# A change to a kernel

A Trainium2 kernel in raw Bass. Each change is traced through the code before it is run; then its result is given, and at the end why.

## The inputs

From the reference program:

~~~python
kernel_name = 'mk_conv_seq_d2_conv_nchw512_9f2b76'
~~~

The reference program's inputs, by name, type and shape:

~~~text
x: float32 [8, 512, 128, 128]
L0_conv_w_down: float32 [256, 2, 3, 3]
L0_conv_w_conv: float32 [8, 2]
L0_conv_w_up: float32 [512]
L1_conv_Wq: float32 [64, 512]
L1_conv_Wk: float32 [64, 512]
L1_conv_Wv: float32 [512, 512]
L1_conv_out_bias: float32 [1, 512, 1]
L1_conv_gamma: float32 [1]
~~~

## The kernel

This version passes the check below. Parts that the changes do not touch are left out, as marked.

~~~python
import concourse.bass as bass
from concourse import mybir
from contextlib import ExitStack
F32 = mybir.dt.float32
ALU = mybir.AluOpType
ACT = mybir.ActivationFunctionType
AX = mybir.AxisListType
B, C, H, W = 8, 512, 128, 128
P = 128
T, S = 2, 2
TS = T * S
HD, WD = H // 2, W // 2
POS = HD * WD
NT = POS // P
K, N = 8, 2
ITERS = 10
EPS = 1e-6
UV, LOW = 64, 8
HW = H * W
BN = B * N
LOG2PI = 1.8378770664093453
CONST_COLS = [("ident", P), ("ones", P), ("dw8", LOW), ("dh_e", H), ("dw_e", W), ("p_sum", 1),
              ("p_row", UV), ("sel_mu", P), ("sel_ex", P), ("mask_x", BN), ("mask_x2", BN),
              ("mask_term", BN), ("block", BN), ("block_k", B), ("is_x2", 1), ("is_x", 1), ("own_rows", B * 2 * B), ("tie", K), ("before", K * K),
              ("pick0", T * K), ("rank", 1)]
CONST_AT, CONST_N = {}, 0
for _name, _width in CONST_COLS:
    CONST_AT[_name] = slice(CONST_N, CONST_N + _width)
    CONST_N += _width
class Chain:
    def __init__(self, eng, sem, start=0):
        self.eng, self.sem, self.n = eng, sem, start
    def link(self, ins):
        self.n = self.n + 1
        ins.then_inc(self.sem, 1)
        self.eng.wait_ge(self.sem, self.n)
FREE = 1
def start_free(eng, sems):
    for sem in sems:
# ... lines 40 to 51 left out
    def sb(self, name, shape):
        return self.ctx.enter_context(self.nc.sbuf_tensor(f"{self.name}_{name}", shape, F32))
    def ps(self, name, shape):
        return self.ctx.enter_context(self.nc.psum_tensor(f"{self.name}_{name}", shape, F32))
    def sem(self, name):
        self.sems.append(self.nc.alloc_semaphore(f"{self.name}_{name}"))
        return self.sems[-1]
# ... lines 59 to 65 left out
SLOTS = 4
# ... lines 67 to 71 left out
def first_pass(nc, x, w_down, p_cols, consts, cst, p_sb, xd, xps):
    xv = x.rearrange("b (t g s) h w -> (b t) g s (h w)", t=T, s=S)
    with Scope(nc, "first") as sc:
# ... lines 75 to 78 left out
        tp = [sc.ps(f"tp{i}", [P, 4, P]) for i in range(SLOTS)]
# ... lines 80 to 90 left out
        copied = [sc.sem(f"copied{i}") for i in range(SLOTS)]
        multiplied = [sc.sem(f"multiplied{i}") for i in range(SLOTS)]
        freq_done, freq_read = sc.sem("freq_done"), sc.sem("freq_read")
        ident = cst[:, CONST_AT["ident"]]
        quads = CH1 * QUADS
        with nc.Block() as block:
# ... lines 97 to 121 left out
            def _(dve):
                dve.wait_ge(top_zero, 1)
                start_free(dve, chunk_free)
                with dve.Fori(0, B) as b:
                    for t in range(T):
                        for c0 in range(0, CH1, 2):
                            i = b * T + t
                            base = (i * (CH1 // 2) + c0 // 2) * TAPS_LEFT
                            for n, (s, dh, dw) in enumerate(TAPS[1:]):
                                for c in (c0, c0 + 1):
# ... lines 132 to 138 left out
                                    nc.vector.scalar_tensor_tensor(
                                        out=acc[c][:, :, left:], in0=tap_window(xt[c], (s, dh, dw), OUT1),
                                        scalar=wd[:, t, k:k + 1], in1=acc[c][:, :, left:],
                                        op0=ALU.mult, op1=ALU.add).then_inc(tapped[c % 2], 1)
# ... lines 143 to 146 left out
            def _(act):
                start_free(act, [freq_read, *copied])
# ... lines 149 to 152 left out
                with act.Fori(0, B) as b:
                    for t in range(T):
                        i = b * T + t
                        for q in range(quads):
                            slot, c = q % SLOTS, q // QUADS
                            if q % QUADS == 0:
                                act.wait_ge(x_in[c], i * 16 + 16)
                                act.wait_ge(stored[c], i + FREE)
                                nc.scalar.activation(acc[c][:, :, :], tap_window(xt[c], TAPS[0], OUT1), ACT.Copy,
# ... lines 162 to 164 left out
                            nc.scalar.activation(xT[slot][:, :, :], tp[slot][:, :, :],
                                                 ACT.Copy).then_inc(copied[slot], 1)
                        act.wait_ge(freq_done, i + 1)
                        for s in range(S):
                            nc.scalar.activation(xps[:, i, s, :], freq_ps[s][:, 0:UV], ACT.Copy
                                                 ).then_inc(freq_read, 1)
            @block.tensor
            def _(pe):
# ... lines 173 to 176 left out
                with pe.Fori(0, B) as b:
                    for t in range(T):
                        i = b * T + t
                        def transpose(q):
                            c, s, r = q // QUADS, q % QUADS // (QUADS // 2), q % (QUADS // 2) * 4
                            slot = q % SLOTS
                            if q % QUADS == 0:
                                pe.wait_ge(x_in[c], i * 16 + 16)
                            pe.wait_ge(copied[slot], i * (quads // SLOTS) + q // SLOTS + FREE)
                            for n in range(4):
                                last = nc.tensor.transpose(tp[slot][:, n, :], xt[c][:, s, 1 + r + n, :], ident)
                            last.then_inc(transposed, 1)
                        def multiply(q):
# ... lines 190 to 193 left out
                            pe.wait_ge(copied[slot], i * (quads // SLOTS) + q // SLOTS + 1 + FREE)
# ... lines 195 to 209 left out
def cluster_pass(nc, cst, xd, ohn, oh_t, later):
    with Scope(nc, "cluster") as sc:
        xx = sc.sb("xx", [P, T, POS])
        xsT = sc.sb("xsT", [P, NT, T, P])
        gram = sc.sb("gram", [P, T, T * P])
        square = sc.sb("square", [P, POS])
        hi, lo, den, inv = (sc.sb(n, [P, T]) for n in ("hi", "lo", "den", "inv"))
        x2 = sc.sb("x2", [P, T])
        wt = sc.sb("wt", [P, T, K])
        prod, dist, near, score, oh = (sc.sb(n, [P, T, K]) for n in ("prod", "dist", "near", "score", "oh"))
        low, best = sc.sb("low", [P, T]), sc.sb("best", [P, T])
        count, rc, empty = sc.sb("count", [P, K]), sc.sb("rc", [P, K]), sc.sb("empty", [P, K])
        rep = sc.sb("rep", [P, T, B * 2, K])
        tp = [sc.ps(f"tp{i}", [P, 4, P]) for i in range(2)]
        gram_ps = [sc.ps(f"gram{t}", [P, 512]) for t in range(T)]
        dot_ps = sc.ps("dot", [P, 512])
        c2_ps = sc.ps("c2", [P, 512])
        cnt_ps = sc.ps("cnt", [P, 512])
        data_in = [sc.sem(f"data_in{t}") for t in range(T)]
        later_in = sc.sem("later_in")
        normal, squared, transposed, copied = (
            sc.sem(n) for n in ("normal", "squared", "transposed", "copied"))
        gram_made, gram_copied = sc.sem("gram_made"), sc.sem("gram_copied")
        dots, prods, c2s, labelled, counted, moved, chain_sem = (
# ... lines 234 to 240 stand in the diff
                for t in range(T):
                    sp.dma_start(xx[:, t, :], xd[0, t, :, :]).then_inc(data_in[t], 16)
                for dst, src in later:
                    sp.dma_start(dst, src).then_inc(later_in, 16)
                sp.wait_ge(later_in, len(later) * 16)
            @block.vector
# ... lines 247 to 260 stand in the diff
                dve.wait_ge(moved, 1)
                dve.wait_ge(squared, T)
                first = ch.n
                per = 13
                with dve.Fori(0, ITERS + 1) as i:
                    ch = Chain(dve, chain_sem, i * per + first)
                    dve.wait_ge(dots, i + 1)
                    dv = dot_ps[:, 0:T * K].rearrange("p (t k) -> p t k", t=T)
                    nc.vector.tensor_tensor(prod[:, :, :], wt[:, :, :], dv, ALU.mult).then_inc(prods, 1)
                    for t in range(T):
                        ch.link(nc.vector.tensor_scalar(dist[:, t, :], dv[:, t, :], -2.0, x2[:, t:t + 1],
                                                        ALU.mult, ALU.add))
                    dve.wait_ge(c2s, i + 1)
                    ch.link(nc.vector.tensor_tensor(dist[:, :, :], dist[:, :, :],
                                                    c2_ps[:, 0:K].unsqueeze(1).broadcast_to([P, T, K]), ALU.add))
                    ch.link(nc.vector.tensor_reduce(low[:, :], dist[:, :, :], AX.X, ALU.min))
                    ch.link(nc.vector.tensor_tensor(near[:, :, :], dist[:, :, :],
                                                    low[:, :].unsqueeze(2).broadcast_to([P, T, K]), ALU.is_le))
                    ch.link(nc.vector.tensor_tensor(
                        score[:, :, :], near[:, :, :],
                        cst[:, CONST_AT["tie"]].unsqueeze(1).broadcast_to([P, T, K]), ALU.mult))
                    ch.link(nc.vector.tensor_reduce(best[:, :], score[:, :, :], AX.X, ALU.max))
                    nc.vector.tensor_tensor(oh[:, :, :], score[:, :, :],
                                            best[:, :].unsqueeze(2).broadcast_to([P, T, K]),
# ... lines 285 to 288 left out
                    ch.link(nc.vector.reciprocal(rc[:, :], count[:, :]))
                    ch.link(nc.vector.tensor_scalar(empty[:, :], cnt_ps[:, 0:K], 0.0, None, ALU.is_equal))
                    ch.link(nc.vector.tensor_tensor(ohn[:, :, :], oh[:, :, :],
                                                    rc[:, :].unsqueeze(1).broadcast_to([P, T, K]), ALU.mult))
                    ch.link(nc.vector.tensor_tensor(wt[:, :, :], wt[:, :, :],
                                                    empty[:, :].unsqueeze(1).broadcast_to([P, T, K]), ALU.mult))
                    ch.link(nc.vector.tensor_tensor(wt[:, :, :], wt[:, :, :], ohn[:, :, :], ALU.add))
                    dve.sem_inc(moved, 1)
                for t in range(T):
                    nc.vector.tensor_copy(rep[:, t, :, :], oh[:, t, :].unsqueeze(1).broadcast_to([P, B * 2, K])
                                          ).then_inc(replicated, 1)
            @block.scalar
            def _(act):
                for t in range(T):
                    act.wait_ge(normal, t + 1)
                    if t:
# ... lines 305 to 314 stand in the diff
                for t in range(T):
                    act.wait_ge(rep_t, t + 1)
                    nc.scalar.activation(oh_t[:, t, :], tp[t][:, 0, :], ACT.Copy).then_inc(rep_copied, 1)
# ... lines 318 to 333 stand in the diff
                                                xsT[:, n, :, :].rearrange("p t g -> p (t g)"),
                                                start=n == 0, stop=n == NT - 1)
                    last.then_inc(gram_made, 1)
                pe.wait_ge(gram_copied, T)
                with pe.Fori(0, ITERS + 1) as i:
                    pe.wait_ge(moved, i + 1)
                    for t in range(T):
                        for t2 in range(T):
                            last = nc.tensor.matmul(dot_ps[:, t * K:(t + 1) * K], gram[:, t2, t * P:(t + 1) * P],
                                                    wt[:, t2, :], start=t2 == 0, stop=t2 == T - 1)
                    last.then_inc(dots, 1)
                    pe.wait_ge(prods, i + 1)
                    for t in range(T):
                        last = nc.tensor.matmul(c2_ps[:, 0:K], ones, prod[:, t, :], start=t == 0, stop=t == T - 1)
                    last.then_inc(c2s, 1)
                    pe.wait_ge(labelled, i + 1)
                    for t in range(T):
                        last = nc.tensor.matmul(cnt_ps[:, 0:K], ones, oh[:, t, :], start=t == 0, stop=t == T - 1)
                    last.then_inc(counted, 1)
                for t in range(T):
                    pe.wait_ge(replicated, t + 1)
                    nc.tensor.transpose(tp[t][:, 0, :], rep[:, t, :, :].rearrange("p a k -> p (a k)"),
                                        ident).then_inc(rep_t, 1)
MEAN_CHUNKS = POS // 512
MEAN_LEAD = MEAN_CHUNKS + 1
def average_pass(nc, cst, q_cols, xd, ohn, ft, xpu):
    with Scope(nc, "average") as sc:
        q_sb = sc.sb("q", [P, NT, UV])
# ... lines 362 to 364 left out
        tp = [sc.ps(f"tp{i}", [P, 4, P]) for i in range(SLOTS)]
# ... lines 366 to 372 left out
        copied = [sc.sem(f"copied{i}") for i in range(SLOTS)]
        multiplied = [sc.sem(f"multiplied{i}") for i in range(SLOTS)]
        ident = cst[:, CONST_AT["ident"]]
        per = NT // 4
        quads = T * per
# ... lines 378 to 380 left out
        with nc.Block() as block:
# ... lines 382 to 390 left out
            def _(pe):
# ... lines 392 to 394 left out
                with pe.Fori(0, B // 2) as h:
                    for a in range(2):
                        b = h * 2 + a
                        d = dbuf[a]
                        def transpose(q):
                            t, n0, slot = q // per, q % per * 4, q % SLOTS
                            if q % per == 0:
                                pe.wait_ge(d_in[a][t], h * 16 + 16)
                            pe.wait_ge(copied[slot], b * turns + q // SLOTS + FREE)
                            for n in range(4):
                                last = nc.tensor.transpose(tp[slot][:, n, :], d[t][:, (n0 + n) * P:(n0 + n + 1) * P],
                                                           ident)
                            last.then_inc(transposed, 1)
                        def multiply(q):
                            t, n0, slot = q // per, q % per * 4, q % SLOTS
                            if q == 0:
                                pe.wait_ge(freq_read[a], h + FREE)
                            pe.wait_ge(copied[slot], b * turns + q // SLOTS + 1 + FREE)
                            for n in range(4):
                                last = nc.tensor.matmul(freq_ps[a][:, t, :], dT[slot][:, n, :], q_sb[:, n0 + n, :],
                                                        start=n0 + n == 0, stop=n0 + n == NT - 1)
# ... lines 416 to 433 left out
            def _(act):
                start_free(act, [*freq_read, *copied])
                with act.Fori(0, B // 2) as h:
                    for a in range(2):
                        b = h * 2 + a
                        for q in range(quads):
# ... lines 440 to 442 left out
                            nc.scalar.activation(dT[slot][:, :, :], tp[slot][:, :, :], ACT.Copy
                                                 ).then_inc(copied[slot], 1)
                        act.wait_ge(multiplied[SLOTS - 1], b * turns + turns + FREE)
                        nc.scalar.activation(xpu[:, :, :].rearrange("p (b t) k -> p b t k", t=T)[:, b, :, :],
                                             freq_ps[a][:, :, :], ACT.Copy).then_inc(freq_read[a], 1)
            @block.vector
            def _(dve):
# ... lines 450 to 453 left out
                with dve.Fori(0, B // 2) as h:
                    for a in range(2):
                        b = h * 2 + a
                        dve.wait_ge(mean_made, b * MEAN_CHUNKS + MEAN_LEAD - MEAN_CHUNKS)
                        nc.vector.tensor_tensor(placed[a][:, :, :, :],
                                                ohn[:, :, :].unsqueeze(2).broadcast_to([P, T, 2 * B, K]),
                                                own[:, b, :].unsqueeze(1).unsqueeze(3).broadcast_to([P, T, 2 * B, K]),
                                                ALU.mult).then_inc(placed_made, 1)
                        for r in range(MEAN_CHUNKS):
                            dve.wait_ge(mean_made, b * MEAN_CHUNKS + r + 1 + MEAN_LEAD)
                            cols = slice(r * 512, (r + 1) * 512)
                            nc.vector.tensor_tensor(flat[:, cols], flat[:, cols], mean_ps[r % 2][:, :], ALU.add
                                                    ).then_inc(mean_taken[r % 2], 1)
CHUNKS_E = NT // 4
def mixture_pass(nc, cst, w_conv, w_up, ft, feat, oh_t, xps, xpu, coef):
    with Scope(nc, "mix") as sc:
        wc = sc.sb("wc", [K, N])
        wu = sc.sb("wu", [P, T, S])
        part = sc.sb("part", [P, UV])
        lift = [sc.sb(f"lift{i}", [P, 4, P]) for i in range(2)]
        diag = sc.sb("diag", [P, P])
        mean_c, square_c, var_c = (sc.sb(n, [P, 1]) for n in ("mean_c", "square_c", "var_c"))
        order, less, rank = sc.sb("order", [P, K, K]), sc.sb("less", [P, K, K]), sc.sb("rank", [P, K])
# ... lines 477 to 484 stand in the diff
        by_chunk = sc.sb("by_chunk", [P, 512])
        logit, resp = sc.sb("logit", [P, NT, BN]), sc.sb("resp", [P, NT, BN])
        top, tot, inv = (sc.sb(n, [P, NT, B]) for n in ("top", "tot", "inv"))
        mud, vard, muc = sc.sb("mud", [P, N]), sc.sb("vard", [P, N]), sc.sb("muc", [P, N])
        c0, c1, box0, box1, ya, yb, ye, y = (sc.sb(n, [P, 1]) for n in ("c0", "c1", "box0", "box1", "ya", "yb",
                                                                      "ye", "y"))
        low = sc.sb("low", [P, B * T, UV])
        ymat, one_gate = sc.sb("ymat", [P, B]), sc.sb("one_gate", [P, T, B])
        tp = [sc.ps(f"tp{i}", [P, 4, P]) for i in range(2)]
        a_ps, b_ps, l_ps, m_ps, n_ps, c_ps = (sc.ps(n, [P, 512]) for n in ("a", "b", "l", "m", "n", "c"))
        const_in, chain_sem = sc.sem("const_in"), sc.sem("chain")
        squared, spread_sum, spread_made, order_made, picked = (
            sc.sem(n) for n in ("squared", "spread_sum", "spread_made", "order_made", "picked"))
        transposed, copied, means, params, weights, logs, logged, terms, scores, shifted, exped, resps, moments, \
# ... lines 499 to 505 stand in the diff
        def k(name):
            return cst[:, CONST_AT[name]]
        groups = NT // 4
        with nc.Block() as block:
            @block.sync
            def _(sp):
                sp.dma_start(wc[:, :], w_conv).then_inc(const_in, 16)
                sp.dma_start(wu[:, :, :], w_up.rearrange("(t g s) -> g t s", t=T, s=S)).then_inc(const_in, 16)
            def parameters(pe, i):
                pe.wait_ge(ready, i + 1)
                nc.tensor.matmul(a_ps[:, 0:BN], k("sel_mu"), ms[:, :], start=True, stop=True)
                nc.tensor.matmul(b_ps[:, 0:BN], k("sel_ex"), ms[:, :], start=True, stop=True).then_inc(means, 1)
# ... lines 518 to 523 stand in the diff
            @block.tensor
            def _(pe):
                pe.wait_ge(const_in, 32)
                for n in range(groups):
                    pe.wait_ge(squared, n + 1)
                    if n >= 2:
                        pe.wait_ge(copied, n - 1)
                    for j in range(4):
                        last = nc.tensor.transpose(tp[n % 2][:, j, :], ft[:, 4 * n + j, :], k("ident"))
                    last.then_inc(transposed, 1)
                pe.wait_ge(spread_sum, 1)
                nc.tensor.matmul(m_ps[:, 0:P], k("ones"), diag[:, :], start=True, stop=True).then_inc(spread_made, 1)
                pe.wait_ge(order_made, 1)
                nc.tensor.matmul(c_ps[:, 0:N], ranked[:, :, :].rearrange("r a k -> r (a k)"), wc[:, :],
# ... lines 538 to 562 stand in the diff
                pe.wait_ge(y_made, 1)
                for t in range(T):
                    last = nc.tensor.matmul(l_ps[:, t * B:(t + 1) * B], oh_t[:, t, :], ymat[:, :],
                                            start=True, stop=True)
                last.then_inc(gated, 1)
            @block.scalar
            def _(act):
                for n in range(groups):
                    act.wait_ge(transposed, n + 1)
                    nc.scalar.activation(feat[:, 4 * n:4 * n + 4, :], tp[n % 2][:, :, :], ACT.Copy
                                         ).then_inc(copied, 1)
                with act.Fori(0, ITERS) as i:
                    act.wait_ge(params, i + 1)
                    nc.scalar.activation(lnv[:, :], var[:, :], ACT.Ln).then_inc(act_chain, 1)
                    nc.scalar.activation(lnw[:, :], wb[:, :], ACT.Ln).then_inc(logged, 1)
                    act.wait_ge(by_chunk_made, i + 1)
                    nc.scalar.activation(by_chunk[:, :], tp[0][:, :, :].rearrange("p j k -> p (j k)"), ACT.Copy
# ... lines 580 to 582 left out
                    act.wait_ge(rows_made, i + 1)
                    nc.scalar.activation(moment_rows[0:BN, :], c_ps[0:BN, 0:P], ACT.Copy
                                         ).then_inc(rows_copied, 1)
# ... lines 586 to 588 left out
            def _(dve):
                ch = Chain(dve, chain_sem)
                dve.wait_ge(const_in, 32)
                def row_sum(out):
                    ch.link(nc.vector.tensor_reduce(
                        part[:, :], ft[:, :, :].rearrange("p n (a c) -> p (n a) c", a=2), AX.X, ALU.add))
                    ch.link(nc.vector.tensor_reduce(out, part[:, :], AX.X, ALU.add))
                row_sum(mean_c[:, :])
                ch.link(nc.vector.tensor_scalar(mean_c[:, :], mean_c[:, :], 1.0 / POS, None, ALU.mult))
                ch.link(nc.vector.tensor_scalar(ft[:, :, :], ft[:, :, :], mean_c[:, 0:1], None, ALU.subtract))
                for n in range(groups):
                    rows = ft[:, 4 * n:4 * n + 4, :]
                    ch.link(nc.vector.tensor_scalar(lift[n % 2][:, :, :], rows, k("is_x2"), k("is_x"),
                                                    ALU.mult, ALU.add))
                    nc.vector.tensor_tensor(rows, rows, lift[n % 2][:, :, :], ALU.mult).then_inc(squared, 1)
                dve.wait_ge(squared, groups)
                row_sum(square_c[:, :])
                ch.link(nc.vector.tensor_scalar(diag[:, :], k("ident"), square_c[:, 0:1], None, ALU.mult))
# ... lines 607 to 612 left out
                mine = var0[:, :].unsqueeze(2).broadcast_to([P, K, K])
                other = var0[:, :].unsqueeze(1).broadcast_to([P, K, K])
# ... lines 615 to 617 left out
                                                k("before").rearrange("p (a c) -> p a c", a=K), ALU.mult))
                ch.link(nc.vector.tensor_tensor(less[:, :, :], less[:, :, :], order[:, :, :], ALU.add))
                ch.link(nc.vector.tensor_reduce(rank[:, :], less[:, :, :], AX.X, ALU.add))
                ch.link(nc.vector.tensor_scalar(ranked[:, :, :],
                                                rank[0:K, :].unsqueeze(1).broadcast_to([K, B * 2, K]),
                                                cst[0:K, CONST_AT["rank"]], None, ALU.is_equal))
                dve.sem_inc(order_made, 1)
                dve.wait_ge(picked, 1)
                ch.link(nc.vector.tensor_copy(wp[:, :], c_ps[:, 0:N]))
                msv = ms[:, :].rearrange("p (b n) -> p b n", n=N)
                for n, (tile, pos) in enumerate(((0, 0), (NT - 1, P - 1))):
                    ch.link(nc.vector.tensor_tensor(msv[:, :, n], ft[:, tile, pos:pos + 1].broadcast_to([P, B]),
                                                    var_c[:, 0:1].broadcast_to([P, B]), ALU.add))
                ch.link(nc.vector.memset(wb[:, :], 1.0 / N))
                ch.link(nc.vector.memset(wide[:, :], 0.0))
                ch.link(nc.vector.memset(moment_rows[:, :], 0.0))
# ... lines 634 to 651 stand in the diff
                    ch.link(nc.vector.tensor_tensor(quad[:, :], quad[:, :], lnv[:, :], ALU.add))
                    ch.link(nc.vector.tensor_tensor(term[:, :], quad[:, :], k("mask_term"), ALU.mult))
                    dve.sem_inc(terms, 1)
                    dve.wait_ge(logs, i + 1)
                    dve.wait_ge(logged, i + 1)
                    ch.link(nc.vector.scalar_tensor_tensor(out=cs[:, :], in0=lnw[:, :], scalar=-0.5 * K * LOG2PI,
                                                           in1=c_ps[:, 0:BN], op0=ALU.add, op1=ALU.add))
                    dve.wait_ge(scores, i + 1)
                    ch.link(nc.vector.tensor_tensor(logit[:, :, :],
                                                    l_ps[:, :].rearrange("p (n c) -> p n c", c=BN),
                                                    cs[:, :].unsqueeze(1).broadcast_to([P, NT, BN]), ALU.add))
                    ch.link(nc.vector.tensor_tensor(top[:, :, :], lv[:, :, :, 0], lv[:, :, :, 1], ALU.max))
                    ch.link(nc.vector.tensor_tensor(lv, lv, top[:, :, :].unsqueeze(3).broadcast_to([P, NT, B, N]),
                                                    ALU.subtract))
                    dve.sem_inc(shifted, 1)
                    dve.wait_ge(exped, i + 1)
                    ch.link(nc.vector.tensor_tensor(tot[:, :, :], lv[:, :, :, 0], lv[:, :, :, 1], ALU.add))
                    ch.link(nc.vector.reciprocal(inv[:, :, :], tot[:, :, :]))
# ... lines 670 to 678 stand in the diff
                    dve.wait_ge(moments, i + 1)
                    ch.link(nc.vector.tensor_tensor(ms[:, :], m_ps[:, 0:BN], rn[:, :], ALU.mult))
                    dve.sem_inc(ready, 1)
                ch = Chain(dve, chain_sem, ITERS * per + first)
                dve_parameters(dve, ch, ITERS)
                for src, dst in ((mu, mud), (var, vard)):
                    ch.link(nc.vector.tensor_tensor(w1[:, :], src[:, :], k("block"), ALU.mult))
                    ch.link(nc.vector.tensor_reduce(dst[:, :], w1[:, :].rearrange("p (b n) -> p n b", n=N),
                                                    AX.X, ALU.add))
                ch.link(nc.vector.tensor_scalar(muc[:, :], mud[:, :], mean_c[:, 0:1], None, ALU.add))
                ch.link(nc.vector.tensor_tensor(c0[:, :], vard[:, 0:1], vard[:, 1:2], ALU.is_le))
                ch.link(nc.vector.tensor_scalar(c1[:, :], c0[:, :], -1.0, 1.0, ALU.mult, ALU.add))
                for box, a, b in ((box0, c0, c1), (box1, c1, c0)):
                    ch.link(nc.vector.tensor_tensor(ya[:, :], muc[:, 0:1], a[:, :], ALU.mult))
                    ch.link(nc.vector.tensor_tensor(yb[:, :], muc[:, 1:2], b[:, :], ALU.mult))
                    ch.link(nc.vector.tensor_tensor(box[:, :], ya[:, :], yb[:, :], ALU.add))
                ch.link(nc.vector.tensor_tensor(ya[:, :], box0[:, :], wp[:, 0:1], ALU.mult))
                ch.link(nc.vector.tensor_tensor(yb[:, :], box1[:, :], wp[:, 1:2], ALU.mult))
                ch.link(nc.vector.tensor_tensor(yb[:, :], ya[:, :], yb[:, :], ALU.add))
                dve.sem_inc(sig_in, 1)
                dve.wait_ge(sig, 1)
                ch.link(nc.vector.tensor_scalar(ye[:, :], ye[:, :], 1.0, None, ALU.add))
                ch.link(nc.vector.reciprocal(y[:, :], ye[:, :]))
# ... lines 702 to 704 left out
                ch.link(nc.vector.tensor_scalar(one_gate[:, :, :].rearrange("p t b -> p (t b)"), l_ps[:, 0:T * B],
                                                1.0, None, ALU.add))
                for t in range(T):
                    ch.link(nc.vector.tensor_tensor(
                        coef[:, :, t, :], one_gate[:, t, :].unsqueeze(2).broadcast_to([P, B, S]),
                        wu[:, t, :].unsqueeze(1).broadcast_to([P, B, S]), ALU.mult))
                cv = coef[:, :, :, :].rearrange("p b t s -> p (b t) s")
                for s in range(S):
                    ch.link(nc.vector.tensor_tensor(low[:, :, :], xpu[:, :, :],
                                                    cv[:, :, s].unsqueeze(2).broadcast_to([P, B * T, UV]), ALU.mult))
                    ch.link(nc.vector.tensor_tensor(xps[:, :, s, :], xps[:, :, s, :], low[:, :, :], ALU.add))
ROWS2 = 8
CH2 = H // ROWS2
DROWS = ROWS2 // 2
# ... lines 719 to 734 left out
def second_pass(nc, x, cst, p_sb, r_sb, inter, wqk_sb, wv_sb, vx, gam, xd, xps, coef, out):
    xv = x.rearrange("b (t g s) h w -> b t g s (h w)", t=T, s=S)
    ov = out.rearrange("b (t g s) h w -> b t g s (h w)", t=T, s=S)
    with Scope(nc, "second") as sc:
# ... lines 739 to 751 left out
        rk, den, rr = sc.sb("rk", [P, H]), sc.sb("den", [P, H]), sc.sb("rr", [P, H])
        pk = [sc.sb(f"pk{i}", [P, H // PIECES, UV]) for i in range(PKBUF)]
        a_sb, a_free, mx = sc.sb("a", [UV, UV]), sc.sb("a_free", [UV, UV]), sc.sb("mx", [UV, P])
        ms = sc.sb("ms", [UV, H])
# ... lines 756 to 758 left out
        tp = [sc.ps(f"tp{i}", [P, 4, P]) for i in range(2)]
# ... lines 760 to 765 left out
        copied = [sc.sem(f"copied{i}") for i in range(2)]
# ... lines 767 to 774 left out
        def k(name, rows=P):
            return cst[0:rows, CONST_AT[name]]
# ... lines 777 to 779 left out
        hi, lo = slice(UV, P), slice(0, UV)
# ... lines 781 to 790 left out
        with nc.Block() as block:
            @block.sync
            def _(sp):
                def load_rows(b, m):
# ... lines 795 to 799 left out
                    at = first - (n * DROWS - 1)
# ... lines 801 to 805 left out
                    sp.dma_start(dd[slot][:, :, at:at + last - first, :].rearrange("g t h w -> g t (h w)"),
# ... lines 807 to 839 left out
            def _(pe):
# ... lines 841 to 886 left out
                def values(q):
                    pe.wait_ge(mx_made, q + 1)
                    nc.tensor.matmul(st[:, 0:C], mx[:, :], vx[0:UV, :], start=True, stop=True)
                    nc.tensor.matmul(st[:, 512:512 + H], k("dw_e", UV), ms[:, :], start=True, stop=True)
# ... lines 891 to 912 left out
                def fill(b, u, n):
# ... lines 914 to 918 left out
                    pe.wait_ge(copied[slot], b * CH2 * FILLS + m * FILLS + (a * FILLS + n) // 2 + FREE)
                    for i in range(TS if n < PAIRS else PAIRS):
# ... lines 921 to 926 left out
                        last = nc.tensor.transpose(tp[slot][:, i, :], src.rearrange("p h w -> p (h w)"), k("ident"))
                    last.then_inc(transposed, 1)
                def multiply(b, u, n):
                    m, a = chunk_of(u), u % 2
                    if n == 0:
                        pe.wait_ge(copied[0], b * CH2 * FILLS + m * FILLS + (a * FILLS + FILLS + 1) // 2 + FREE)
                        pe.wait_ge(copied[1], b * CH2 * FILLS + m * FILLS + (a * FILLS + FILLS) // 2 + FREE)
# ... lines 934 to 952 left out
            def _(act):
                start_free(act, copied)
                act.sem_inc(scaled, CHUNK_LEAD)
                def stage(q, u):
                    if u == 2:
                        act.wait_ge(qk_made, q + 1)
                        nc.scalar.activation(qk[:, :, :].rearrange("p a k -> p (a k)"), st[0:UV, 0:2 * UV], ACT.Copy)
                        nc.scalar.activation(vx[0:UV, :], st[0:UV, 512:1024], ACT.Copy).then_inc(qk_copied, 1)
                    elif u == 4:
                        act.wait_ge(g_made, q + 1)
                        nc.scalar.activation(grams[:, 0:3, :].rearrange("p a k -> p (a k)"), st[0:UV, 0:3 * UV],
                                             ACT.Copy).then_inc(g_copied, 1)
# ... lines 965 to 967 left out
                    elif u == 24:
                        act.wait_ge(pk_used, q * PIECES + PIECES)
                        nc.scalar.activation(a_sb[:, :], st[0:UV, 0:UV], ACT.Copy).then_inc(a_copied, 1)
                    elif u == 30:
                        act.wait_ge(v_made, q + 1)
                        nc.scalar.activation(vt[:, :], st[:, 0:C], ACT.Copy, scale=gam[:, 0:1]).then_inc(vt_made, 1)
# ... lines 974 to 984 left out
                def copy(b, u, more):
# ... lines 986 to 989 left out
                    if u % UNITS < 2:
                        act.wait_ge(vt_made, b + u // UNITS + 1)
                        for rows, e in ((lo, 0), (hi, 1)):
                            nc.scalar.activation(left[a][rows, e:HALF:2, :, :].rearrange("p h n g -> p h (n g)"),
                                                 vt[rows, :].unsqueeze(1).broadcast_to([UV, PAIRS, C]), ACT.Copy)
                    for n in range(FILLS):
                        slot = (a * FILLS + n) % 2
                        act.wait_ge(transposed, (b * CH2 + m) * 2 * FILLS + a * FILLS + n + 1 + FILL_LEAD)
                        if n < PAIRS:
                            nc.scalar.activation(left[a][lo, 2 * n + 1, :, :], tp[slot][lo, :, :], ACT.Copy)
                            nc.scalar.activation(left[a][hi, 2 * n, :, :], tp[slot][hi, :, :], ACT.Copy
                                                 ).then_inc(copied[slot], 1)
                        else:
                            nc.scalar.activation(right[a][lo, 0:HALF:2, :], tp[slot][lo, 0:PAIRS, :], ACT.Copy)
                            nc.scalar.activation(right[a][hi, 1:HALF:2, :], tp[slot][hi, 0:PAIRS, :], ACT.Copy
                                                 ).then_inc(copied[slot], 1)
# ... lines 1006 to 1020 left out
            def _(dve):
# ... lines 1022 to 1024 left out
                for i in range(2):
                    for rows, e in ((hi, 0), (lo, 1)):
                        nc.vector.tensor_copy(right[i][rows, e:HALF:2, :],
                                              inter[rows, 0:W].unsqueeze(1).broadcast_to([UV, PAIRS, W])
                                              ).then_inc(set_up, 1)
                dve.wait_ge(set_up, SET_UP)
                def take_rows(q, n):
                    rows = slice(n % 2 * H // 2, (n % 2 + 1) * H // 2)
                    dve.wait_ge(half_made, q * 4 + n + 1)
                    nc.vector.tensor_tensor(
                        m1[:, :, :], st[0:UV, 0:half].rearrange("p (h v) -> p h v", v=LOW),
                        k("dh_e", UV)[:, rows].unsqueeze(2).broadcast_to([UV, H // 2, LOW]), ALU.mult
                    ).then_inc(half_taken, 1)
                def take_columns(q, n, ch):
                    rows = slice(n % 2 * H // 2, (n % 2 + 1) * H // 2)
# ... lines 1040 to 1042 left out
                    ch.link(nc.vector.tensor_tensor(
                        work[:, :, :], st[:, half:2 * half].rearrange("p (h v) -> p h v", v=LOW),
                        k("dw8").unsqueeze(1).broadcast_to([P, H // 2, LOW]), ALU.mult))
                    nc.vector.tensor_reduce(lam2[:, n // 2, rows], work[:, :, :], AX.X, ALU.add
                                            ).then_inc(lam2_made, 1)
                def over_lam(q, e):
                    rows = slice(e * rows_pk, (e + 1) * rows_pk)
                    if e >= PKBUF:
                        dve.wait_ge(pk_used, q * PIECES + e - PKBUF + 1)
                    nc.vector.tensor_tensor(pk[e % PKBUF][:, :, :], p_sb[:, rows, :],
                                            rk[:, rows].unsqueeze(2).broadcast_to([P, rows_pk, UV]),
                                            ALU.mult).then_inc(pk_made, 1)
                def stage(b, ahead, u, ch):
# ... lines 1056 to 1068 left out
                    elif 15 <= u < 15 + PIECES // 2:
                        if u == 15:
                            dve.wait_ge(root_made, q + 1)
                            ch.link(nc.vector.reciprocal(rk[:, :], lam[:, 1, :]))
                        over_lam(q, 2 * (u - 15))
                        over_lam(q, 2 * (u - 15) + 1)
                    elif u == 24:
                        dve.wait_ge(a_copied, q + 1)
                        nc.vector.scalar_tensor_tensor(out=a_free[:, :], in0=k("p_row", UV), scalar=a_sb[:, 0:1],
                                                       in1=a_sb[:, :], op0=ALU.mult, op1=ALU.add
                                                       ).then_inc(a_freed, 1)
                    elif u == 26:
                        dve.wait_ge(m_made, q + 1)
                        nc.vector.tensor_copy(mx[:, :].rearrange("p (e k) -> p e k", e=2),
                                              st[0:UV, 512:512 + UV].unsqueeze(1).broadcast_to([UV, 2, UV]))
                        nc.vector.tensor_scalar(ms[:, :], k("dh_e", UV), st[0:UV, 512 + UV:512 + UV + 1], float(P),
                                                ALU.mult, ALU.mult).then_inc(mx_made, 1)
                    elif u == FACTORS:
                        dve.wait_ge(v_made, q + 1)
                        ch.link(nc.vector.scalar_tensor_tensor(out=den[:, :], in0=lam[:, 0, :], scalar=float(HW),
                                                               in1=st[:, 512:512 + H], op0=ALU.mult, op1=ALU.add))
# ... lines 1090 to 1092 left out
                        ch.link(nc.vector.reciprocal(rr[:, :], den[:, :]))
                        dve.sem_inc(factors_made, 1)
                def weight(b, m, part_n):
# ... lines 1096 to 1106 left out
                    last = nc.vector.tensor_tensor(
                        (mid[c], part)[r][:, :, :, :].rearrange("p t (i e) w -> p t i e w", e=2)[:, :, :, 1 - e, :],
                        dd[c][:, :, e + r:e + r + DROWS, :],
                        row_w[:, 2 * e + r, n * DROWS:(n + 1) * DROWS].unsqueeze(1).unsqueeze(3)
                        .broadcast_to([P, T, DROWS, WD]), ALU.mult)
                    if part_n == 3:
                        last.then_inc(weighted, 1)
                def interpolate(b, m):
                    c = m % 2
                    dve.wait_ge(weighted, b * CH2 + m + 1 + CHUNK_LEAD)
                    nc.vector.tensor_tensor(mid[c][:, :, :, :], mid[c][:, :, :, :], part[:, :, :, :], ALU.add
                                            ).then_inc(interpolated, 1)
                def frequencies(b, m):
                    c, n = m % 2, m % CH2
                    dve.wait_ge(transposed, (b * CH2 + m) * 2 * FILLS - 2 * FILLS + FILL_LEAD)
                    rows = slice(n * ROWS2, (n + 1) * ROWS2)
                    nc.vector.tensor_tensor(zt[c][:, :, :], p_sb[:, rows, :],
                                            rr[:, rows].unsqueeze(2).broadcast_to([P, ROWS2, UV]),
                                            ALU.mult).then_inc(zt_made, 1)
                def add(b, u, n):
# ... lines 1127 to 1130 left out
                    nc.vector.tensor_tensor(xt[i][:, n // S, n % S, :, :], ob[n][:, :, :],
                                            xt[i][:, n // S, n % S, :, :], ALU.add).then_inc(added[n], 1)
# ... lines 1133 to 1146 left out
                def step(b, u, more):
# ... lines 1148 to 1150 left out
                    for n in range(BANKS):
                        add(b, u, n)
# ... lines 1153 to 1161 left out
def program(nc, x, w_down, w_conv, w_up, wqk, wv, bias, gamma, consts, p_cols, q_cols, r_cols, inter_cols, out):
    xd = nc.dram_tensor("downsampled", (B, T, P, POS), F32, kind="Internal").ap()
    with Scope(nc, "all") as sc:
# ... lines 1165 to 1174 left out
        later = [(inter[:, :], inter_cols), (r_sb[:, :], r_cols), (wqk_sb[:, :, :], wqk), (wv_sb[:, :, :], wv),
                 (vx[UV:UV + 1, :], bias),
                 (gam[:, :], gamma.rearrange("(a b) -> a b", b=1).broadcast_to([P, 1]))]
        with Scope(nc, "gates") as sg:
# ... lines 1179 to 1182 left out
            ft = sg.sb("ft", [P, NT, P])
            average_pass(nc, cst, q_cols, xd, ohn, ft, xpu)
            feat = sg.sb("feat", [P, NT, P])
            mixture_pass(nc, cst, w_conv, w_up, ft, feat, oh_t, xps, xpu, coef)
        second_pass(nc, x, cst, p_sb, r_sb, inter, wqk_sb, wv_sb, vx, gam, xd, xps, coef, out)
def shape_constants():
# ... lines 1189 to 1205 left out
    q = (du[:, None, :, None] * du[None, :, None, :]).astype(f).reshape(NT, P, UV)
    q_cols = q.transpose(1, 0, 2).reshape(P, NT * UV)
# ... lines 1208 to 1219 left out
    col_b = np.arange(BN) // N
# ... lines 1221 to 1223 left out
    wide = {
        "ident": np.eye(P), "ones": np.ones((P, P)),
        "sel_mu": row[:, None] == (rb * 16 + rk)[None, :], "sel_ex": row[:, None] == (rb * 16 + 8 + rk)[None, :],
        "mask_x": block * (rf == 0)[:, None], "mask_x2": -0.5 * block * (rf == 1)[:, None],
# ... lines 1228 to 1230 left out
        "before": np.tile((np.arange(K)[None, :] < np.arange(K)[:, None]).reshape(1, -1), (P, 1)),
        "pick0": (row[:, None, None] + P * np.arange(T)[None, :, None] == picks[None, None, :]).reshape(P, T * K),
        "dw8": d, "dh_e": np.concatenate([np.repeat(d.T, LOW, 0)] * 2), "dw_e": np.concatenate([d.T] * (P // LOW)),
        "p_sum": np.concatenate([p_sum.reshape(UV, 1) / HW, np.ones((P - UV, 1))]),
# ... lines 1235 to 1262 left out
~~~

## The check

Each version is built for the chip and then run in the instruction-level simulator with its race detector on. The run must end, and the outputs must be finite and agree with the reference within bounds. A version can fail by a data race, a semaphore race, a deadlock, NaN or inf, wrong values, a read of memory that it has not written, or a refusal by the build. The simulator fills memory that was never written with NaN and refuses most reads of bytes that still belong to an earlier tile.

## Change 1, to the kernel above

~~~diff
--- before.py
+++ after.py
@@ -234,7 +234,7 @@
             sc.sem(n) for n in ("dots", "prods", "c2s", "labelled", "counted", "moved", "chain"))
         replicated, rep_t, rep_copied = sc.sem("replicated"), sc.sem("rep_t"), sc.sem("rep_copied")
         ident, ones = cst[:, CONST_AT["ident"]], cst[:, CONST_AT["ones"]]
-        groups = NT // 2
+        groups = NT // 4
         with nc.Block() as block:
             @block.sync
             def _(sp):
@@ -247,14 +247,14 @@
             def _(dve):
                 ch = Chain(dve, chain_sem)
                 for t in range(T):
+                    col = slice(t, t + 1)
                     dve.wait_ge(data_in[t], 16)
-                    ch.link(nc.vector.tensor_reduce(hi[:, t:t + 1], xx[:, t, :], AX.X, ALU.max))
-                    ch.link(nc.vector.tensor_reduce(lo[:, t:t + 1], xx[:, t, :], AX.X, ALU.min))
-                ch.link(nc.vector.tensor_tensor(den[:, :], hi[:, :], lo[:, :], ALU.subtract))
-                ch.link(nc.vector.tensor_scalar(den[:, :], den[:, :], 1e-12, None, ALU.max))
-                ch.link(nc.vector.reciprocal(inv[:, :], den[:, :]))
-                for t in range(T):
-                    nc.vector.tensor_scalar(xx[:, t, :], xx[:, t, :], lo[:, t:t + 1], inv[:, t:t + 1],
+                    nc.vector.tensor_reduce(hi[:, col], xx[:, t, :], AX.X, ALU.max)
+                    ch.link(nc.vector.tensor_reduce(lo[:, col], xx[:, t, :], AX.X, ALU.min))
+                    ch.link(nc.vector.tensor_tensor(den[:, col], hi[:, col], lo[:, col], ALU.subtract))
+                    ch.link(nc.vector.tensor_scalar(den[:, col], den[:, col], 1e-12, None, ALU.max))
+                    ch.link(nc.vector.reciprocal(inv[:, col], den[:, col]))
+                    nc.vector.tensor_scalar(xx[:, t, :], xx[:, t, :], lo[:, col], inv[:, col],
                                             ALU.subtract, ALU.mult).then_inc(normal, 1)
                 nc.vector.tensor_copy(wt[:, :, :].rearrange("p t k -> p (t k)"),
                                       cst[:, CONST_AT["pick0"]]).then_inc(moved, 1)
@@ -305,10 +305,10 @@
                         act.wait_ge(squared, t)
                     nc.scalar.activation(square[:, :], xx[:, t, :], ACT.Square,
                                          accum_out=x2[:, t:t + 1]).then_inc(squared, 1)
-                for n in range(groups):
-                    act.wait_ge(transposed, n + 1)
-                    nc.scalar.activation(xsT[:, 2 * n:2 * n + 2, :, :].rearrange("p a t g -> p (a t) g"),
-                                         tp[n % 2][:, :, :], ACT.Copy).then_inc(copied, 1)
+                    for n in range(groups):
+                        act.wait_ge(transposed, t * groups + n + 1)
+                        nc.scalar.activation(xsT[:, 4 * n:4 * n + 4, t, :], tp[n % 2][:, :, :], ACT.Copy
+                                             ).then_inc(copied, 1)
                 for t in range(T):
                     act.wait_ge(gram_made, t + 1)
                     nc.scalar.activation(gram[:, t, :], gram_ps[t][:, 0:T * P], ACT.Copy).then_inc(gram_copied, 1)
@@ -318,16 +318,16 @@
                 act.wait_ge(rep_copied, T)
             @block.tensor
             def _(pe):
-                pe.wait_ge(normal, T)
-                for n in range(groups):
-                    if n >= 2:
-                        pe.wait_ge(copied, n - 1)
-                    for a in range(2):
-                        for t in range(T):
-                            at = (2 * n + a) * P
-                            last = nc.tensor.transpose(tp[n % 2][:, 2 * a + t, :], xx[:, t, at:at + P], ident)
-                    last.then_inc(transposed, 1)
-                pe.wait_ge(copied, groups)
+                for t in range(T):
+                    pe.wait_ge(normal, t + 1)
+                    for n in range(groups):
+                        if t or n >= 2:
+                            pe.wait_ge(copied, t * groups + n - 1)
+                        for a in range(4):
+                            at = (4 * n + a) * P
+                            last = nc.tensor.transpose(tp[n % 2][:, a, :], xx[:, t, at:at + P], ident)
+                        last.then_inc(transposed, 1)
+                pe.wait_ge(copied, T * groups)
                 for t in range(T):
                     for n in range(NT):
                         last = nc.tensor.matmul(gram_ps[t][:, 0:T * P], xsT[:, n, t, :],
@@ -477,8 +477,8 @@
         var0 = sc.sb("var0", [P, K])
         ranked = sc.sb("ranked", [K, B * 2, K])
         wp = sc.sb("wp", [P, N])
-        ms, mu, mu2, var, iv, quad, lnv, w1, w2, wmat, term, lnw, wb, cs, rs, rn = (
-            sc.sb(n, [P, BN]) for n in ("ms", "mu", "mu2", "var", "iv", "quad", "lnv", "w1", "w2", "wmat", "term",
+        ms, mu, mu2, var, iv, quad, lnv, w1, w2, mu_x, term, lnw, wb, cs, rs, rn = (
+            sc.sb(n, [P, BN]) for n in ("ms", "mu", "mu2", "var", "iv", "quad", "lnv", "w1", "w2", "mu_x", "term",
                                         "lnw", "wb", "cs", "rs", "rn"))
         wide = sc.sb("wide", [P, CHUNKS_E * (P + BN)])
         moment_rows = sc.sb("moment_rows", [P, P])
@@ -499,7 +499,7 @@
             masses, ready = (sc.sem(n) for n in ("transposed", "copied", "means", "params", "weights", "logs",
                                                  "logged", "terms", "scores", "shifted", "exped", "resps",
                                                  "moments", "masses", "ready"))
-        rows_made, rows_copied = sc.sem("rows_made"), sc.sem("rows_copied")
+        rows_made, rows_copied, resps_summed = (sc.sem(n) for n in ("rows_made", "rows_copied", "resps_summed"))
         by_chunk_made, by_chunk_copied = sc.sem("by_chunk_made"), sc.sem("by_chunk_copied")
         gated, sig, sig_in = sc.sem("gated"), sc.sem("sig"), sc.sem("sig_in")
         y_made, act_chain = sc.sem("y_made"), sc.sem("act_chain")
@@ -518,6 +518,7 @@
             def dve_parameters(dve, ch, i):
                 dve.wait_ge(means, i + 1)
                 ch.link(nc.vector.tensor_copy(mu[:, :], a_ps[:, 0:BN]))
+                nc.vector.tensor_tensor(mu_x[:, :], mu[:, :], k("mask_x"), ALU.mult)
                 ch.link(nc.vector.tensor_tensor(mu2[:, :], mu[:, :], mu[:, :], ALU.mult))
                 ch.link(nc.vector.tensor_tensor(var[:, :], b_ps[:, 0:BN], mu2[:, :], ALU.subtract))
                 ch.link(nc.vector.tensor_scalar(var[:, :], var[:, :], EPS, EPS, ALU.add, ALU.max))
@@ -538,25 +539,26 @@
                                  start=True, stop=True).then_inc(picked, 1)
                 with pe.Fori(0, ITERS) as i:
                     parameters(pe, i)
-                    pe.wait_ge(terms, i + 1)
-                    nc.tensor.matmul(c_ps[:, 0:BN], k("ones"), term[:, :], start=True, stop=True).then_inc(logs, 1)
                     pe.wait_ge(weights, i + 1)
                     for r in range(CHUNKS_E):
                         last = nc.tensor.matmul(tp[0][:, :, :].rearrange("p j k -> p (j k)"), wide[:, r * P:(r + 1) * P],
                                                 ft[:, 4 * r:4 * r + 4, :].rearrange("p n k -> p (n k)"),
                                                 start=r == 0, stop=r == CHUNKS_E - 1)
                     last.then_inc(by_chunk_made, 1)
+                    pe.wait_ge(terms, i + 1)
+                    nc.tensor.matmul(c_ps[:, 0:BN], k("ones"), term[:, :], start=True, stop=True).then_inc(logs, 1)
                     pe.wait_ge(by_chunk_copied, i + 1)
                     for j in range(4):
                         last = nc.tensor.transpose(l_ps[:, j * P:(j + 1) * P], by_chunk[:, j * P:(j + 1) * P],
                                                    k("ident"))
                     last.then_inc(scores, 1)
                     pe.wait_ge(resps, i + 1)
-                    nc.tensor.matmul(n_ps[:, 0:BN], k("ones"), rs[:, :], start=True, stop=True).then_inc(masses, 1)
                     for n in range(NT):
                         last = nc.tensor.matmul(c_ps[0:BN, 0:P], resp[:, n % 4 * CHUNKS_E + n // 4, :],
                                                 feat[:, n, :], start=n == 0, stop=n == NT - 1)
                     last.then_inc(rows_made, 1)
+                    pe.wait_ge(resps_summed, i + 1)
+                    nc.tensor.matmul(n_ps[:, 0:BN], k("ones"), rs[:, :], start=True, stop=True).then_inc(masses, 1)
                     pe.wait_ge(rows_copied, i + 1)
                     nc.tensor.transpose(m_ps[:, 0:P], moment_rows[:, :], k("ident")).then_inc(moments, 1)
                 parameters(pe, ITERS)
@@ -634,18 +636,17 @@
                 dve.sem_inc(ready, 1)
                 first = ch.n
                 lv = logit[:, :, :].rearrange("p n (b c) -> p n b c", c=N)
-                per = 22
+                per = 19
                 with dve.Fori(0, ITERS) as i:
                     ch = Chain(dve, chain_sem, i * per + first)
                     dve_parameters(dve, ch, i)
                     dve.sem_inc(params, 1)
                     ch.link(nc.vector.reciprocal(iv[:, :], var[:, :]))
-                    ch.link(nc.vector.tensor_tensor(w1[:, :], mu[:, :], iv[:, :], ALU.mult))
+                    nc.vector.tensor_tensor(w1[:, :], mu_x[:, :], iv[:, :], ALU.mult)
                     ch.link(nc.vector.tensor_tensor(w2[:, :], iv[:, :], k("mask_x2"), ALU.mult))
-                    ch.link(nc.vector.tensor_tensor(wmat[:, :], w1[:, :], k("mask_x"), ALU.mult))
                     nc.vector.tensor_tensor(
                         wide[:, :].rearrange("p (r c) -> p r c", c=P + BN)[:, :, 0:BN],
-                        wmat[:, :].unsqueeze(1).broadcast_to([P, CHUNKS_E, BN]),
+                        w1[:, :].unsqueeze(1).broadcast_to([P, CHUNKS_E, BN]),
                         w2[:, :].unsqueeze(1).broadcast_to([P, CHUNKS_E, BN]), ALU.add).then_inc(weights, 1)
                     ch.link(nc.vector.tensor_tensor(quad[:, :], mu2[:, :], iv[:, :], ALU.mult))
                     dve.wait_ge(act_chain, i + 1)
@@ -670,9 +671,9 @@
                     ch.link(nc.vector.tensor_tensor(
                         resp[:, :, :].rearrange("p n (b c) -> p n b c", c=N), lv,
                         inv[:, :, :].unsqueeze(3).broadcast_to([P, NT, B, N]), ALU.mult))
-                    ch.link(nc.vector.tensor_reduce(rs[:, :], resp[:, :, :].rearrange("p n c -> p c n"),
-                                                    AX.X, ALU.add))
                     dve.sem_inc(resps, 1)
+                    nc.vector.tensor_reduce(rs[:, :], resp[:, :, :].rearrange("p n c -> p c n"),
+                                            AX.X, ALU.add).then_inc(resps_summed, 1)
                     dve.wait_ge(masses, i + 1)
                     ch.link(nc.vector.reciprocal(rn[:, :], n_ps[:, 0:BN]))
                     ch.link(nc.vector.tensor_scalar(wb[:, :], n_ps[:, 0:BN], 1.0 / POS, None, ALU.mult))
~~~

### Trace

1. The diff, in order.
 - Cluster: `groups` goes from NT//2 = 16 to NT//4 = 8 (NT = 4096/128 = 32).
 - Cluster DVE: hi, lo, den, inv and the normalisation run per column t; the `hi` reduce loses its link.
 - Cluster ACT: the `xsT` copies move inside the t loop, four position tiles of one t each; `transposed` and `copied` now reach 16.
 - Cluster PE: the transposes follow the same t, n order over tp[0] and tp[1].
 - Mixture tiles: `wmat` becomes `mu_x`, shape [P, BN]. A new semaphore `resps_summed` appears.
 - `dve_parameters`: an unlinked write of `mu_x`.
 - Mixture PE: the `by_chunk` matmuls into tp[0] move ahead of the `terms` wait; the `masses` matmul moves after the rows matmuls.
 - Mixture DVE: `per` goes from 22 to 19; w1 and rs lose links; the `wmat` op goes.

2. Cluster DVE. Is `hi` finished when `den` reads it? The `lo` reduce is issued after it on VectorE and carries the increment that `ch.link` waits for. The Trainium skill's PSUM page describes VectorE's queue as strict FIFO, and an increment attached to an engine instruction fires on that instruction's completion, so the wait after `lo` covers `hi`. The links number 4 per t, 8 in all; `first = ch.n` takes up the 8, and `per = 13` in that loop is untouched. The in-place write of xx[:, t, :] follows the waits for both reduces. For t = 1 it touches other bytes than the xx[:, 0, :] that ACT and PE are reading.

3. Cluster PE and ACT. For t = 0, n = 0 and 1 there is no wait, and tp[0], tp[1] are fresh. At n = 2, `copied` >= 1 covers group 0. At n = 7, `copied` >= 6 covers group 5, the last user of tp[1]. At t = 1, n = 0, `copied` >= 7 covers group 6 in tp[0]; at n = 1, >= 8 covers group 7; at n = 7, >= 14 covers group 13. ACT waits `t * groups + n + 1`, which is 1 to 16, matching one increment per group. The final wait is 16 of 16. The slice `xsT[:, 4 * n:4 * n + 4, t, :]` is [P, 4, P], equal to tp's shape, and tiles 0..31 are all written for both t.

4. Could the cluster block stick? DVE waits `squared` >= 2. ACT gives the second Square after eight copies of t = 0, which need PE's eight groups of t = 0, which need `normal` >= 1. DVE issues both normalisations before its wait on `squared`, so that chain moves.

5. `mu_x` and w1. `mu_x` reads mu after the mu link, and is covered by the following mu2 link. w1 reads `mu_x` after the iv link; w1 itself is covered by the w2 link before `wide` reads both. The mask now multiplies before iv instead of after, which gives the same product for a 0/1 mask. The extra call with ITERS writes `mu_x` that nothing reads. The tail's w1 writes come many links after the last `wide`.

6. `per`. Links in one trip: mu, mu2, var, var again (4); iv, w2 (6); quad (7); quad plus lnv, term (9); cs (10); logit, top, subtract (13); tot, inv, resp (16); rn, wb (18); ms (19). The constant 19 fits.

7. `rs` and `resps`. `resps` is raised after the resp link, and the rows matmuls read only resp and feat. `resps_summed` is attached to the rs reduce, and PE waits for it before `rs[:, :]` is the moving operand. rs is rewritten a trip later, after DVE has waited on `masses`. c_ps: DVE's cs read ends before `resps`, and the next trip's logs matmul comes after PE's `rows_copied` wait.

8. The moved matmuls write tp[0]. Who used tp[0] last? In trip 0 it is the feat prologue: PE transposes group n into `tp[n % 2]` and ACT copies it into feat. PE's waits there are `pe.wait_ge(copied, n - 1)` for n = 2..7, so the largest is `copied` >= 6, covering groups 0..5. Group 6 lies in tp[0], and its ACT copy raises `copied` to 7. PE never waits for 7 in the printed code.

9. Does another wait order ACT's copy of group 6 before the first `by_chunk` matmul? Before it PE waits `spread_sum`, `order_made`, `ready` >= 1 and `weights` >= 1, all raised by DVE. The printed DVE lines up to `weights` wait on const_in, squared, picked and means: a DMA, DVE itself and PE. None comes from ACT. In trip 0 DVE's first printed wait on ACT is `dve.wait_ge(act_chain, i + 1)`, which stands after `weights` and before `terms`. Lines 607 to 612 and 615 to 617 are left out and are not guessed at.

10. What did the removed order supply? With `pe.wait_ge(terms, i + 1)` first, PE was behind DVE's `act_chain` wait, hence behind ACT's Ln, which ACT's FIFO puts behind all eight feat copies. Now `weights` alone releases PE. A slow ACT may still be reading tp[0] for group 6 while PE writes the same whole 2 KiB bank with start=True. Engines are unsynchronised, and the Trainium skill's PSUM page states that a TensorE write and a ScalarE read of one bank and quadrant at once is a collision that the hardware does not arbitrate.

11. Later trips. From trip 1 on, PE has passed `by_chunk_copied` >= i, so tp[0] is free then. feat is first read by the rows matmuls, still after `terms`, hence after `act_chain` and ACT's copies. The fault is confined to trip 0.

12. Weighing. The cluster rewrite, the counts and the rs split hold. One unordered pair remains: ACT's read of tp[0] for feat group 6 against PE's first `by_chunk` matmul. The DVE work between probably leaves ACT ample time, so values would likely be right, but no printed semaphore orders the pair, and a race detector should report it. A left-out wait in DVE's prologue is the only way out. The forecast is a data race in the mixture pass.

Verdict before the run: it fails with a data race (chance of passing: 12 in 100).

### Result

The version failed with a data race.

~~~text
PsumBankConflict: PSUM bank conflict (core 0): PE WRITE(mix_tp0) and the earlier Activation READ(mix_tp0) both use PSUM bank 0, partitions 0-31, and nothing orders them: the earlier instruction is Activation instruction #1285 and engine PE is only synchronized with Activation instructions through #1284.
Prior Instruction I-4238 : ACT Activation wait:S[mix_transposed]>=7 out=[dt.float32@gates_feat_set+3072:[[4096, 128], [1, 512]]] in=[dt.float32@mix_tp0_set:[[512, 128], [1, 512]], 0, 1, 0] func=ActivationFunctionType.Copy  update:S[mix_copied]++1
Current Instruction I-4163 :  PE Matmult wait:S[mix_weights]>=R[PE_tmp_4157] out=[dt.float32@mix_tp0_set:[[512, 128], [1, 512]]] in=[dt.float32@gates_ft_set:[[4096, 128], [1, 512]], dt.float32@mix_wide_set:[[1152, 128], [1, 128]]] start_tensor_calc=True stop_tensor_calc=False tile_size=(128, 128) tile_position=(0, 0) 
~~~

## Trying a fix

Step 8 found this fault. Activation #1285 waits `mix_transposed` >= 7 and writes `gates_feat` at 3072 = 6 * 512, so it copies group 6; #1284 is group 5, PE's `copied` >= 6. PE needs `copied` >= 7 before the loop; 8 also frees tp[1].

~~~diff
--- before.py
+++ after.py
@@ -538,4 +538,5 @@
                 nc.tensor.matmul(c_ps[:, 0:N], ranked[:, :, :].rearrange("r a k -> r (a k)"), wc[:, :],
                                  start=True, stop=True).then_inc(picked, 1)
+                pe.wait_ge(copied, groups)
                 with pe.Fori(0, ITERS) as i:
                     parameters(pe, i)
~~~

All eight feat copies on ACT now precede the first `by_chunk` matmul; later trips are held by `by_chunk_copied`. ACT raises `copied` exactly `groups` = 8 times, needing only transposes that PE issued earlier, so the wait cannot stick. The reordered `masses` and `logs` matmuls, `per` = 19 and the unlinked `mu_x`, w1 and rs writes check out on the printed lines. What remains is a fault in later code that the first stop hid. Chance of passing: 92 in 100.

The patched version passed the check.

The run confirms that the wait closes the conflict and that no second fault stood behind it; the patched version was not run on a chip. The patch cures the fault and keeps the moved matmuls. It gives up the overlap of ACT's last two feat copies with the first `parameters` matmuls. A wait for 7 would free `tp[0]`, and it could stand just before the `by_chunk` matmuls.

## Why change 1 failed

The deciding rule is in the Trainium skill's PSUM page: engines touching one bank and quadrant need ordering, and the hardware neither stalls nor arbitrates. Before the change, the wait on `terms` protected these lines, through DVE's `act_chain` wait and ACT's queue order. A chip has no order here either: an ACT copy that overlaps the matmuls would collide, raise an error and likely read wrong data, and one that starts after them would read their output. How often a chip would meet this was not measured.

The trace in hindsight. The forecast was right. Steps 8 to 10 decided it. The recounts hold: 4 + 4 links in the cluster prologue, `copied` up to 14 in its loop and 16 at its end, 19 links per mixture trip. Step 9's claim that DVE raises `spread_sum` rests on left-out lines, as does its silence on other waits there; the result settles that no hidden wait orders the pair. The patched version keeps the cluster rewrite and the rs split and passes, which agrees with steps 2 to 7. Step 12's ample time for ACT is a guess, not run.

To carry over. When work is moved ahead of a wait, list every ordering that wait carried indirectly, and check the last users of each buffer that it writes, since a lagging slot wait such as `n - 1` leaves the final groups uncovered.
